# A change to a kernel

A Trainium2 kernel in raw Bass. Each change is traced through the code before it is run; then its result is given, and at the end why.

## The inputs

From the reference program:

~~~python
kernel_name = 'mk_seq_postln_d2_jaxref_r8_2ad373'
~~~

The reference program's inputs, by name, type and shape:

~~~text
L0_attn_x: float32 [1, 1024, 256]
L0_attn_Wq: float32 [16, 256, 16]
L0_attn_bq: float32 [16, 16]
L0_attn_Wk: float32 [16, 256, 16]
L0_attn_bk: float32 [16, 16]
L0_attn_Wv: float32 [16, 256, 16]
L0_attn_bv: float32 [16, 16]
L0_attn_Wo: float32 [256, 256]
L0_attn_bo: float32 [256]
L0_ffn_w_router: float32 [8, 256]
L0_ffn_wg: float32 [8, 128, 256]
L0_ffn_wu: float32 [8, 128, 256]
L0_ffn_wd: float32 [8, 256, 128]
L0_ffn_sw_gate: float32 [512, 256]
L0_ffn_sw_up: float32 [512, 256]
L0_ffn_sw_down: float32 [256, 512]
L0_ffn_gate_w: float32 [1, 256]
L1_attn_wq: float32 [256, 256]
L1_attn_wk: float32 [256, 256]
L1_attn_wv: float32 [256, 256]
L1_attn_wo: float32 [256, 256]
L1_ffn_Wg: float32 [256, 4]
L1_ffn_bg: float32 [4]
L1_ffn_W1: float32 [4, 256, 1024]
L1_ffn_W2: float32 [4, 1024, 256]
~~~

## The kernel

This version passes the check below. Parts that the changes do not touch are left out, as marked.

~~~python
from contextlib import ExitStack
import numpy as np
import concourse.bass as bass
from concourse import mybir
F32 = mybir.dt.float32
F32R = mybir.dt.float32r
BF16 = mybir.dt.bfloat16
U32 = mybir.dt.uint32
ALU = mybir.AluOpType
ACT = mybir.ActivationFunctionType
AX = mybir.AxisListType
P = 128
T = 1024
D = 256
H = 16
HD = D // H
NT = T // P
KD = D // P
HALF = 512
EPS = 1e-5
MASKED = -3.0e38
E0 = 8
I0 = 128
CH = E0 + 512 // I0
CW = 2 * (D // P) * I0 + D
NR0 = E0 + 2
E1 = 4
H1 = 1024
CAP = T // E1
MT1 = H1 // P
C_ID, C_CM, C_CMT, C_T8, C_T4, C_IOTA, C_SLOT, C_TRI, C_TOK, C_REV, C_END = 0, 128, 256, 384, 448, 464, 720, 722, 850, 858, 866
ROWS = 3 * HD
SIDE = P // 2
TOP = SIDE - 2
QUADS = P // (2 * HD)
# ... lines 36 to 41 stand in the diff
        super().__init__()
        self.nc, self.numbers = nc, []
    def __call__(self, name):
        sem = self.enter_context(self.nc.semaphore(name))
        self.numbers.append(sem.num)
        return sem
    def clear(self):
        numbers = sorted(self.numbers)
        starts = [n for n in numbers if n - 1 not in numbers]
        ends = [n + 1 for n in numbers if n + 1 not in numbers]
        with self.nc.Block() as block:
            @block.sync
            def _(sp):
                for start, end in zip(starts, ends):
                    sp.sem_clear(range(start, end))
def product(pe, out, lhs, rhs, first, last):
    (lh, ll), (rh, rl) = lhs, rhs
    pe.matmul(out, lh, rl, start=first, stop=False, skip_group_check=True)
    pe.matmul(out, ll, rh, start=False, stop=False, skip_group_check=True)
    return pe.matmul(out, lh, rh, start=False, stop=last, skip_group_check=True)
def load_and_split(nc, mem, dram):
    with ExitStack() as ctx:
        sem = lambda name: mem["semaphore"](name)
        x_raw = ctx.enter_context(nc.sbuf_tensor("x_raw", [P, KD, T], F32))
        w_raw = ctx.enter_context(nc.sbuf_tensor("w_raw", [P, 4, KD * D], F32))
        consts_in, x_in, w_in = sem("consts_in"), [sem("x0_in"), sem("x1_in")], [sem("w0_in"), sem("w1_in")]
        rest_in = sem("rest_in")
        x_high, w_high, low_done, preset = sem("x_high"), sem("w_high"), sem("low_done"), sem("preset")
        block = ctx.enter_context(nc.Block())
        @block.sync
        def _(sp):
            for k in range(KD):
                sp.dma_start(x_raw[:, k, :], dram["x_t"][:, k, :]).then_inc(x_in[k], 16)
            for n in range(2):
                sp.dma_start(w_raw[:, 2 * n:2 * n + 2, :], dram["w_attn"][:, 2 * n:2 * n + 2, :]).then_inc(w_in[n], 16)
            sp.dma_start(mem["consts"][:, :], dram["consts"]).then_inc(consts_in, 16)
            sp.dma_start(mem["bias_qk"][:, :], dram["bias_qk"]).then_inc(rest_in, 16)
            sp.dma_start(mem["bias_v"][:, :], dram["bias_v"]).then_inc(rest_in, 16)
            sp.dma_start(mem["last_raw"][:, :, :], dram["w_last"]).then_inc(rest_in, 16)
            sp.dma_start(mem["bias_g"][:, :], dram["bias_g"].broadcast_to([P, E1])).then_inc(rest_in, 16)
            sp.wait_ge(rest_in, 16 * 4)
        @block.scalar
        def _(act):
            for k in range(KD):
                act.wait_ge(x_in[k], 16)
                act.activation(mem["xt_h"][:, k, :], x_raw[:, k, :], ACT.Copy).then_inc(x_high, 1)
            for n in range(2):
                w = slice(2 * n, 2 * n + 2)
                act.wait_ge(w_in[n], 16)
                act.activation(mem["wa_h"][:, w, :], w_raw[:, w, :], ACT.Copy).then_inc(w_high, 1)
        @block.gpsimd
# ... lines 93 to 99 stand in the diff
            dve.memset(mem["v_ones"][:, :, :, HD:2 * HD], 1.0).then_inc(preset, 1)
            dve.memset(mem["wide_mask"][:, 0:T - P], 0.0).then_inc(preset, 1)
            dve.memset(mem["eps"][:, :], EPS).then_inc(preset, 1)
            dve.memset(mem["max_parts"][:, :].bitcast(F32), 0.0).then_inc(preset, 1)
            for k in range(KD):
                dve.wait_ge(x_high, k + 1)
                dve.tensor_tensor(mem["xt_l"][:, k, :], x_raw[:, k, :], mem["xt_h"][:, k, :].bitcast(F32),
                                  ALU.subtract).then_inc(low_done, 1)
            for n in range(2):
                w = slice(2 * n, 2 * n + 2)
                dve.wait_ge(w_high, n + 1)
                dve.tensor_tensor(mem["wa_l"][:, w, :], w_raw[:, w, :], mem["wa_h"][:, w, :].bitcast(F32),
                                  ALU.subtract).then_inc(low_done, 1)
            dve.wait_ge(consts_in, 16)
            dve.tensor_copy(mem["wide_mask"][:, T - P:T], mem["consts"][:, C_CM:C_CMT]).then_inc(low_done, 1)
def attention(nc, mem, dram, layer):
    causal, rope = layer == 0, layer == 1
    ps = mem["ps"]
    units = [(t, m, n) for m in range(KD) for t in "qk" for n in range(2)]
    w_o = 9 if rope else 3
# ... lines 120 to 125 stand in the diff
        return NT - 1 - s % NT
    def keys_end(qt):
# ... lines 128 to 133 stand in the diff
        sem = lambda name: mem["semaphore"](f"{name}_{layer}")
        sb = lambda name, shape, dt=F32: ctx.enter_context(nc.sbuf_tensor(f"{name}_{layer}", shape, dt))
        probs = sb("probs", [P, 4, T])
        part_rows = sb("part_rows", [P, 8, T], F32R)
        halves = lambda n: probs[:, n, :].rearrange("p (u c) -> p u c", u=2)
        flat, turned = halves(0), halves(1)
        parts = part_rows[:, :, :].rearrange("p (g l) t -> p g l t", l=2)
        masked_scores = mem["y_sums"][:, 1, :, :]
        tables = probs[:, 2:4, :]
        yt_h, yt_l = part_rows[:, 0:4:2, :], part_rows[:, 1:4:2, :]
        y_raw, normed, inverse = (mem["y_sums"][:, n, :, :] for n in range(3))
        v_ones, row_max = mem["v_ones"], mem["row_max"]
        max_rows = sb("max_rows", [P, 2, 32])
        sums, turned_sums, own = (sb(name, [P, 2, T // QUADS]) for name in ("sums", "turned_sums", "own"))
        own_parts = sb("own_parts", [P, 2, 2, T // QUADS], F32R)
        shared_sums = sb("shared_sums", [P, H // KD * T // P])
        unit_ready, unit_out, high_ready = sem("unit_ready"), sem("unit_out"), sem("high_ready")
        low_ready = [sem("low_ready0"), sem("low_ready1")]
        rope_step = sem("rope_step")
# ... lines 153 to 159 stand in the diff
        group_in, group_done = [sem("group0_in"), sem("group1_in")], sem("group_done")
        group_out, inverse_in = [sem("group0_out"), sem("group1_out")], [sem("inverse0_in"), sem("inverse1_in")]
        group_normed, group_high, group_low = sem("group_normed"), sem("group_high"), sem("group_low")
        own_step, own_stored = sem("own_step"), sem("own_stored")
        ident_ready = sem("ident_ready")
        tables_in = [sem("tables0_in"), sem("tables1_in")]
        o_ready, o_out = sem("o_ready"), sem("o_out")
        norm = NormStage(nc, ctx, mem, f"a{layer}", first_bank=3, source=None if rope else lambda t: out_bank(t))
        mem["first_in"] = [sem("first0_in"), sem("first1_in"), sem("router_in")]
        block = ctx.enter_context(nc.Block())
        def bank(b, a=0, n=HALF):
            return ps[:, b * HALF + a:b * HALF + a + n]
        def stack(name, h, rows):
# ... lines 173 to 179 stand in the diff
            for c in transfers:
                dst = part_rows[rows, 2:4, :].bitcast(F32).rearrange("p l (i c x) -> p c l i x", c=QUADS, x=STRIP)[:, c, :, :, :]
                queue.dma_start(dst, own_parts[c * 2 * HD:c * 2 * HD + HD, h % 2, :, :].bitcast(F32)
                                .rearrange("p l (i x) -> p l i x", x=STRIP)).then_inc(own_stored, 16)
        def out_bank(t):
            return bank(3 + t // 2, t % 2 * D, D)
        def by_strips(a):
            return a.rearrange("p (c i x) -> p c i x", c=QUADS, x=STRIP)
        def by_tokens(a):
            return a.rearrange("p (i c x) -> p c i x", c=QUADS, x=STRIP)
        @block.sync
        def _(sp):
            def load_stacks(h):
                rows, g = slice(h % 8 * HD, (h % 8 + 1) * HD), h // 8 * 2
                q, k = parts[rows, g, :, :].bitcast(F32), parts[rows, g + 1, :, :].bitcast(F32)
                both, third = slice(0, 2 * HD), slice(2 * HD, ROWS)
                for name, into, src in (("q_stack", both, q[:, 0:1, :].broadcast_to([HD, 2, T])), ("k_stack", both, k),
                                        ("q_stack", third, q[:, 1, :]), ("k_stack", third, k[:, 0, :])):
                    sp.dma_start(stack(name, h, into).bitcast(F32), src).then_inc(loaded[h % 4], 16)
            def load_max(h):
                sp.wait_ge(max_ready, h + 1)
                for i in range(4):
                    dst = stack("q_stack", h, slice(TOP, SIDE)).bitcast(F32).rearrange("l (t i c) -> l t i c", i=4, c=32)[:, :, i, :]
                    sp.dma_start(dst, max_rows[32 * i:32 * i + 2 * NT, h % 2, :]).then_inc(max_loaded[h % 4], 16)
            if rope:
                for n in range(2):
                    cols = slice(n * HALF, (n + 1) * HALF)
# ... lines 207 to 222 left out
            def spread_group(g):
                sp.wait_ge(group_out[g], 16)
                for h in range(*GROUPS[g]):
                    rows = slice(h % 8 * HD, (h % 8 + 1) * HD)
                    sp.dma_start(inverse[rows, g, :], dram["sum_rows"][h:h + 1].broadcast_to([HD, T])).then_inc(inverse_in[g], 16)
            for h in range(H):
                if h + 4 < H:
                    sp.wait_ge(st_ready, st_number((h + 1) * NT))
                    load_stacks(h + 4)
                if h + 2 < H:
# ... lines 233 to 242 left out
            store_heads(sp, H - 2, range(QUADS), own_step, 5)
            sp.wait_ge(own_stored, 16 * QUADS)
            sp.wait_ge(group_low, 2)
            raw, r_raw = (chunks_memory if layer == 0 else experts_memory)(mem)
            for n in range(2):
                first = dram["w_chunks0"][n] if layer == 0 else dram["w_experts1"][0, n]
                sp.dma_start(raw[:, n, :], first).then_inc(mem["first_in"][n], 16)
                if n == 0:
                    sp.dma_start(r_raw, dram[f"w_router{layer}"]).then_inc(mem["first_in"][2], 16)
        @block.tensor
        def _(pe):
            def unit(u):
                t, m, n = units[u]
                if u >= 4:
                    pe.wait_ge(unit_out, u - 3)
                cols = slice(n * HALF, (n + 1) * HALF)
                for r, name in enumerate([t, t + "p"][:1 + rope]):
                    for k in range(KD):
                        w = slice(k * D + m * P, k * D + (m + 1) * P)
                        mm = product(pe, bank(2 * (u % 4) + r),
                                     (mem["wa_h"][:, w_at[name], w], mem["wa_l"][:, w_at[name], w]),
                                     (mem["xt_h"][:, k, cols], mem["xt_l"][:, k, cols]), k == 0, k == KD - 1)
                mm.then_inc(unit_ready, 1)
            def project_v(t):
                if t < 2:
                    pe.wait_ge(unit_out, 5)
                else:
                    pe.wait_ge(v_out, t - 1)
                for k in range(KD):
                    toks, w = slice(t * P, (t + 1) * P), slice(k * D, (k + 1) * D)
                    mm = product(pe, bank(t % 2, 0, D), (mem["xt_h"][:, k, toks], mem["xt_l"][:, k, toks]),
                                 (mem["wa_h"][:, w_at["v"], w], mem["wa_l"][:, w_at["v"], w]), k == 0, k == KD - 1)
                mm.then_inc(v_ready, 1)
            def scores(s, n):
                h, qt = s // NT, query_tile(s)
                parts_of = pieces(0, keys_end(qt))
                if n >= len(parts_of):
                    return
                a, b = parts_of[n]
# ... lines 282 to 289 stand in the diff
                    mm.then_inc(scores_ready, 1)
            def idle_scores(s, n):
# ... lines 292 to 298 stand in the diff
                h, kt, at = t // NT, t % NT, st_number(t) + n
                if n >= len(st_pieces(t)):
                    return
                a, b = st_pieces(t)[n]
                if kt == 0 and n == 0:
                    pe.wait_ge(max_loaded[h % 4], 64 * (h // 4 + 1))
                if at >= 3:
                    pe.wait_ge(exp_done, at - 2)
                pe.matmul(bank(at % 3, 0, b - a), stack("k_stack", h, slice(0, SIDE))[:, kt * P:(kt + 1) * P],
                          stack("q_stack", h, slice(0, SIDE))[:, a:b], start=True, stop=True).then_inc(st_ready, 1)
            def times_v(t):
                h, kt = t // NT, t % NT
                first = kt if causal else 0
                if kt == 0 and h:
                    pe.wait_ge(sums_out, h)
                pe.wait_ge(exp_done, st_number(t + 1))
                if causal:
                    pe.wait_ge(masked, t + 1)
                for c in range(QUADS):
                    out = bank(7, h % 2 * (T // QUADS) + first * STRIP, (NT - first) * STRIP)
                    cols = probs[:, t % 4, :].rearrange("p (i c x) -> p c i x", c=QUADS, x=STRIP)[:, c, first:, :]
                    mm = pe.matmul(out[c * 2 * HD:(c + 1) * 2 * HD, :], v_ones[:, h, kt, :], cols,
                                   start=kt == 0, stop=True, skip_group_check=True)
                if kt == NT - 1:
                    mm.then_inc(pv_ready, 1)
            def keep_warm(b, n):
                pe.matmul(bank(b, 0, n), mem["wa_h"][:, 0, 0:P], mem["xt_h"][:, 0, 0:n], start=True, stop=True)
            for u in range(8):
                unit(u)
            for t in range(EARLY_V[layer]):
                project_v(t)
            for s in range(LEAD):
                if s < 2:
                    pe.wait_ge(unit_out, s + 7)
                scores(s, 0)
                scores(s, 1)
                if s + EARLY_V[layer] < NT:
                    project_v(s + EARLY_V[layer])
            pe.wait_ge(v_out, NT)
            for t in range(H * NT):
                for n in range(2):
                    transposed_scores(t, n)
                    if t + LEAD < H * NT:
# ... lines 342 to 352 stand in the diff
                    for part in ("xt_l", "xt_h"):
                        pe.matmul(out_bank(t)[:, k * P:(k + 1) * P], mem[part][:, k, toks], mem["ident_r"][:, :],
                                  start=k == 0 and part == "xt_l" and t % 2 == 0, stop=False, skip_group_check=True)
            def project_out(t, k):
                rows, toks, w = slice(0, P - k * HD), slice(t * P, (t + 1) * P), slice(k * D, (k + 1) * D)
                product(pe, out_bank(t), (yt_h[rows, k, toks], yt_l[rows, k, toks]),
                        (mem["wa_h"][rows, w_o, w], mem["wa_l"][rows, w_o, w]), rope and k == 0 and t % 2 == 0, False)
            def project_last(t):
                n, toks = (H - 1) % 2, slice(t * STRIP, (t + 1) * STRIP)
                for c in range(QUADS):
                    rows = slice(c * 2 * HD, (c + 1) * 2 * HD)
                    mm = pe.matmul(out_bank(t)[rows, :], own[rows, n, toks], mem["last_raw"][rows, layer, :],
                                   start=False, stop=True, skip_group_check=True)
                mm.then_inc(o_ready, 1)
            pe.wait_ge(scores_free, H * NT)
            if not rope:
                pe.wait_ge(ident_ready, 1)
                for t in range(NT):
                    residual(t)
            for g in range(2 if rope else 1):
                tiles = range(4 * g, 4 * g + 4) if rope else range(NT)
                if g == 0:
                    pe.wait_ge(group_low, 1)
                for t in tiles:
                    project_out(t, 0)
                if g == 0:
                    pe.wait_ge(group_low, 2)
# ... lines 380 to 388 left out
        def _(act):
            for u, (t, m, n) in enumerate(units):
                g = u // 2
                act.wait_ge(unit_out, u + 1)
                act.activation(parts[:, g, 0, n * HALF:(n + 1) * HALF], flat[:, u % 2, :], ACT.Copy
# ... lines 394 to 398 left out
            for tile in range(EARLY_V[layer]):
                v_to_sbuf(tile)
            for s in range(LEAD):
                if s + EARLY_V[layer] < NT:
                    v_to_sbuf(s + EARLY_V[layer])
# ... lines 404 to 408 left out
            def take_sums(h):
                act.wait_ge(pv_ready, h + 1)
                if h >= 2:
                    act.wait_ge(sums_written, 32 * (h - 1))
                act.activation(sums[:, h % 2, :], bank(7, h % 2 * (T // QUADS), T // QUADS), ACT.Copy).then_inc(sums_out, 1)
            if not rope:
                act.activation(mem["ident_r"][:, :], mem["consts"][:, C_ID:C_ID + P], ACT.Copy).then_inc(ident_ready, 1)
            act.wait_ge(low_ready[0], 4)
            act.wait_ge(low_ready[1], 4)
            for t in range(H * NT):
                exps(t)
                if t % NT == 1 and t > NT:
                    take_sums(t // NT - 1)
            norm.scalar(act)
        @block.gpsimd
        def _(pool):
            def unit_low(u):
                g, n = u // 2, u % 2
                high, low = [parts[:, g, l, n * HALF:(n + 1) * HALF] for l in range(2)]
                pool.wait_ge(high_ready, u + 1)
                pool.tensor_tensor(low, flat[:, u % 2, :], high.bitcast(F32), ALU.subtract).then_inc(low_ready[u // 4], 1)
            def write_sums(h):
                pool.wait_ge(sums_out, h + 1)
                pool.dma_start(dram["head_sums"][h], sums[:, h % 2, :]).then_inc(sums_written, 16)
                pool.dma_start(dram["sum_rows"][h].rearrange("(c x) -> c x", c=QUADS), sums[HD:P:2 * HD, h % 2, :]
                               ).then_inc(sums_written, 16)
            def load_sums(h):
                pool.wait_ge(sums_written, 32 * (h + 1))
# ... lines 437 to 446 stand in the diff
                    pool.affine_select(block_of, block_of, [[1, P]], ALU.is_ge, 0.0, base=0, channel_multiplier=-1).then_inc(masked, 1)
                if h and kt == 3 and h < H - 1:
                    write_sums(h - 1)
                if h and kt == 6 and h < H - 1:
                    load_sums(h - 1)
        @block.vector
        def _(dve):
            def unit_to_flat(u):
                t, m, n = units[u]
                dve.wait_ge(unit_ready, u + 1)
                if u >= 2:
                    dve.wait_ge(low_ready[(u - 2) // 4], (u - 2) % 4 + 1)
                src, dst = bank(2 * (u % 4)), flat[:, u % 2, :]
                scale = HD ** -0.5 if t == "q" else 1.0
                if not rope:
                    bias = mem["bias_qk"][:, 2 * (t == "k") + m:2 * (t == "k") + m + 1]
                    dve.tensor_scalar(dst, src, bias, scale, ALU.add, ALU.mult).then_inc(unit_out, 1)
                else:
                    cols = slice(n * HALF, (n + 1) * HALF)
                    if u < 2:
                        dve.wait_ge(tables_in[n], 16)
                    dve.scalar_tensor_tensor(out=dst, in0=src, scalar=scale, in1=tables[:, 0, cols],
                                             op0=ALU.mult, op1=ALU.mult).then_inc(rope_step, 1)
                    dve.scalar_tensor_tensor(out=turned[:, u % 2, :], in0=bank(2 * (u % 4) + 1), scalar=scale,
                                             in1=tables[:, 1, cols], op0=ALU.mult, op1=ALU.mult
                                             ).then_inc(rope_step, 1)
                    dve.wait_ge(rope_step, 2 * u + 2)
                    dve.tensor_tensor(dst, dst, turned[:, u % 2, :], ALU.add).then_inc(unit_out, 1)
            def tile_max(s):
                h, qt = s // NT, query_tile(s)
# ... lines 477 to 494 stand in the diff
            def unit_low(u):
                g, n = u // 2, u % 2
                high, low = [parts[:, g, l, n * HALF:(n + 1) * HALF] for l in range(2)]
                dve.wait_ge(high_ready, u + 1)
                dve.tensor_tensor(low, flat[:, u % 2, :], high.bitcast(F32), ALU.subtract).then_inc(low_ready[0], 1)
            for u in range(8):
                unit_to_flat(u)
                if not rope and 1 <= u <= 4:
                    unit_low(u - 1)
            def invert_group(g):
                rows = slice(0, T * (GROUPS[g][1] - GROUPS[g][0]) // 64)
                dve.wait_ge(group_in[g], 16)
# ... lines 507 to 516 stand in the diff
                dve.tensor_tensor(by_tokens(normed[rows, g, :]), by_strips(y_raw[rows, g, :]), by_strips(inverse[rows, g, :]), ALU.mult
                                  ).then_inc(group_normed, 1)
                dve.wait_ge(group_normed, g + 1)
                split(yt_h[rows, g, :], yt_l[rows, g, :], normed[rows, g, :], mem["bias_v"][rows, g:g + 1], group_high, g + 1, group_low)
            def split(high, low, src, bias, high_done, count, low_done):
                if rope:
                    dve.tensor_copy(high, src).then_inc(high_done, 1)
                    dve.wait_ge(high_done, count)
                    dve.tensor_tensor(low, src, high.bitcast(F32), ALU.subtract).then_inc(low_done, 1)
                else:
                    dve.tensor_scalar(high, src, bias, None, ALU.add).then_inc(high_done, 1)
                    dve.wait_ge(high_done, count)
                    dve.scalar_tensor_tensor(out=low, in0=src, scalar=bias, in1=high.bitcast(F32), op0=ALU.add, op1=ALU.subtract
                                             ).then_inc(low_done, 1)
            def own_head(h, src):
                n, count = h % 2, 5 * (h - (H - 2))
                dve.stream_shuffle(turned_sums[:, n, :], src, [HD + i % HD for i in range(2 * HD)]).then_inc(own_step, 1)
                dve.wait_ge(own_step, count + 1)
                dve.reciprocal(turned_sums[:, n, :], turned_sums[:, n, :]).then_inc(own_step, 1)
                dve.wait_ge(own_step, count + 2)
                dve.tensor_tensor(own[:, n, :], src, turned_sums[:, n, :], ALU.mult).then_inc(own_step, 1)
                if h == H - 1:
                    if not rope:
                        dve.wait_ge(own_step, count + 3)
                        dve.tensor_scalar(own[:, n, :], own[:, n, :], mem["bias_v"][:, KD + n:KD + n + 1], None, ALU.add).then_inc(own_step, 1)
                    return
                dve.wait_ge(own_step, count + 3)
# ... lines 544 to 546 left out
            dve.wait_ge(sums_out, H - 1)
            own_head(H - 2, sums[:, (H - 2) % 2, :])
            group(1, slice(0, P - 2 * HD))
            dve.wait_ge(pv_ready, H)
            own_head(H - 1, bank(7, (H - 1) % 2 * (T // QUADS), T // QUADS))
# ... lines 552 to 558 left out
def norm_statistics(dve, stats, mv, rows, t, step, count):
    dve.bn_stats(stats[:, t % 2, :], rows).then_inc(step, 1)
# ... lines 561 to 569 left out
class NormStage:
    def __init__(self, nc, ctx, mem, name, first_bank=4, last=False, source=None):
        self.mem, self.last, self.count, self.first_bank = mem, last, 0, first_bank
        self.source = source or (lambda t: mem["x"][:, t, :])
        sb = lambda n, shape: ctx.enter_context(nc.sbuf_tensor(f"{n}_{name}", shape, F32))
        sem = lambda n: mem["semaphore"](f"{n}_{name}")
# ... lines 576 to 580 left out
        self.turned, self.high, self.low = sem("x_turned"), sem("xt_high"), sem("xt_low")
    def wait_normed(self, engine, tiles):
        engine.wait_ge(self.normed[tiles > 4], tiles if tiles <= 4 else tiles - 4)
    def bank(self, n):
        return self.mem["ps"][:, (self.first_bank + n) * HALF:(self.first_bank + n + 1) * HALF]
# ... lines 586 to 589 left out
    def invert(self, dve, g):
# ... lines 591 to 594 left out
        if g:
            for t in range(4, NT):
                dve.tensor_scalar(self.mem["x"][:, t, :], self.source(t), self.mv[:, t, 0:1], self.rstd[:, t:t + 1],
                                  ALU.subtract, ALU.mult).then_inc(self.normed[1], 1)
            return
        dve.scalar_tensor_tensor(out=self.shift[:, tiles], in0=self.mv[:, tiles, 0], scalar=-1.0, in1=self.rstd[:, tiles],
                                 op0=ALU.mult, op1=ALU.mult).then_inc(self.shift_ready, 1)
    def scalar(self, act):
# ... lines 603 to 612 left out
        if not self.last:
            for n in range(4):
                k, g = n % 2, n // 2
                act.wait_ge(self.turned, n + 1)
                act.activation(self.mem["xt_h"][:, k, g * HALF:(g + 1) * HALF], self.bank(n), ACT.Copy).then_inc(self.high, 1)
# ... lines 618 to 625 left out
    def vector(self, dve):
        self.invert(dve, 1)
        if not self.last:
            for n in range(4):
                k, g = n % 2, n // 2
                dve.wait_ge(self.high, n + 1)
                xh = self.mem["xt_h"][:, k, g * HALF:(g + 1) * HALF]
                dve.tensor_tensor(self.mem["xt_l"][:, k, g * HALF:(g + 1) * HALF], self.bank(n), xh.bitcast(F32),
                                  ALU.subtract).then_inc(self.low, 1)
class Router:
    def __init__(self, nc, ctx, mem, name, columns, turned_bank, out, by_expert=None):
        self.mem, self.e, self.out = mem, columns, out
        sb = lambda n, shape, dt=F32: ctx.enter_context(nc.sbuf_tensor(f"{n}_{name}", shape, dt))
        sem = lambda n: mem["semaphore"](f"{n}_{name}")
        self.by_expert = sb("by_expert", [2 * columns, T])[:, :] if by_expert is None else by_expert
        self.rows = [mem["ps"][0:2 * columns, (turned_bank + n) * HALF:(turned_bank + n + 1) * HALF] for n in range(2)]
# ... lines 642 to 646 left out
    def products(self, pe):
        pe.wait_ge(self.low_ready, 1)
        for n in range(2):
            cols = slice(n * HALF, (n + 1) * HALF)
            for k in range(KD):
                pe.matmul(self.rows[n], self.parts[:, k, :, :].rearrange("p l e -> p (l e)"), self.mem["xt_h"][:, k, cols],
                          start=k == 0, stop=False, skip_group_check=True)
                mm = pe.matmul(self.rows[n][0:self.e, :], self.parts[:, k, 0, :], self.mem["xt_l"][:, k, cols],
# ... lines 655 to 663 left out
    def vector(self, dve, raw):
        dve.wait_ge(self.high_ready, 1)
        dve.tensor_tensor(self.parts[:, :, 1, :], raw.rearrange("p (k e) -> p k e", k=KD), self.parts[:, :, 0, :].bitcast(F32),
                          ALU.subtract).then_inc(self.low_ready, 1)
    def vector_copy(self, dve, n):
        dve.wait_ge(self.product_ready, n + 1)
        dve.tensor_copy(self.by_expert[:, n * HALF:(n + 1) * HALF], self.rows[n]).then_inc(self.product_out, 1)
    def sums(self, first, last):
        return self.out.rearrange("p (t l e) -> p t e l", l=2, e=self.e)[:, :, first:last, :]
class TopTwo:
    def __init__(self, nc, ctx, mem, name, experts, tri):
        self.mem, self.e, self.tri = mem, experts, tri
        sb = lambda n, shape: ctx.enter_context(nc.sbuf_tensor(f"{n}_{name}", shape, F32))
        sem = lambda n: mem["semaphore"](f"{n}_{name}")
# ... lines 678 to 687 left out
    def vector(self, dve):
        e, step = self.e, self.step
        flat = lambda a: a[:, :, :].rearrange("p t (e j) -> p t e j", j=e)
        mine = self.logits[:, :, :].unsqueeze(3).broadcast_to([P, NT, e, e])
# ... lines 692 to 695 left out
        dve.tensor_tensor(flat(self.above), other, mine, ALU.is_gt).then_inc(step, 1)
        dve.tensor_tensor(flat(self.equal), other, mine, ALU.is_equal).then_inc(step, 1)
        dve.wait_ge(step, 1)
        dve.tensor_tensor(self.shifted[:, :, :], self.logits[:, :, :], wide(self.top), ALU.subtract).then_inc(self.shift_ready, 1)
        dve.wait_ge(step, 3)
        dve.tensor_tensor(self.equal[:, :, :], self.equal[:, :, :], tri, ALU.mult).then_inc(step, 1)
# ... lines 702 to 707 left out
        dve.scalar_tensor_tensor(out=self.expd[:, :, :], in0=self.chosen[:, :, :], scalar=2.0, in1=self.expd[:, :, :],
                                 op0=ALU.is_lt, op1=ALU.mult).then_inc(step, 1)
# ... lines 710 to 714 left out
        dve.tensor_tensor(self.weights[:, :, :], self.expd[:, :, :], wide(self.inv), ALU.mult).then_inc(self.done, 1)
def mixture_0(nc, mem, dram):
    ps, x, xt = mem["ps"], mem["x"], (mem["xt_h"], mem["xt_l"])
    with ExitStack() as ctx:
        sem = lambda name: mem["semaphore"](f"{name}_m0")
# ... lines 720 to 723 left out
        gated = sb("gated", [P, 2, HALF])
        hidden = sb("hidden", [P, 2, HALF])
# ... lines 726 to 735 left out
        router = Router(nc, ctx, mem, "m0", NR0, 4, ps[:, 6 * HALF:6 * HALF + 2 * NT * NR0])
# ... lines 737 to 740 left out
        def bank(b):
            return ps[:, b * HALF:(b + 1) * HALF]
        def down_bank(t):
            return ps[:, (4 + t // 2) * HALF + (t % 2) * D:(4 + t // 2) * HALF + (t % 2 + 1) * D]
# ... lines 745 to 753 left out
        def _(pool):
            def low(c, b, w, high, done):
                pool.wait_ge(high, c + 1)
                pool.tensor_tensor(w_l[:, b, w], raw[:, b, w], w_h[:, b, w].bitcast(F32), ALU.subtract).then_inc(done, 1)
            low(0, 0, UPW, up_high, up_low)
            with pool.Fori(0, CH // 2 - 1) as i:
                for b in range(2):
                    low(i * 2 + (b + 1), 1 - b, UPW, up_high, up_low)
                    low(i * 2 + b, b, DNW, dn_high, dn_low)
            low(CH - 1, 1, UPW, up_high, up_low)
            low(CH - 2, 0, DNW, dn_high, dn_low)
            low(CH - 1, 1, DNW, dn_high, dn_low)
            pool.wait_ge(next_high, 1)
            pool.tensor_tensor(mem["wa_l"][:, 4:10, :], w_next[:, :, :], mem["wa_h"][:, 4:10, :].bitcast(F32), ALU.subtract
                               ).then_inc(next_low, 1)
        @block.tensor
        def _(pe):
            def up(c, b):
                pe.wait_ge(up_low, c + 1)
                for n in range(2):
                    pe.wait_ge(hidden_ready, c * 2 + (n + 1))
                    cols = slice(n * HALF, (n + 1) * HALF)
# ... lines 776 to 803 left out
        def _(act):
# ... lines 805 to 809 left out
            def silu(c, b):
                for n in range(2):
# ... lines 812 to 815 left out
                    act.activation(h_h[:, b, n * HALF:(n + 1) * HALF], hidden[:, n, :], ACT.Copy).then_inc(hh_ready, 1)
# ... lines 817 to 848 left out
        def _(dve):
            def multiply(c, b):
                for n in range(2):
                    dve.wait_ge(silu_ready, c * 2 + (n + 1))
                    dve.tensor_tensor(hidden[:, n, :], gated[:, n, :], bank(U + n), ALU.mult).then_inc(hidden_ready, 1)
                    dve.wait_ge(hh_ready, c * 2 + (n + 1))
                    cols = slice(n * HALF, (n + 1) * HALF)
                    dve.tensor_tensor(h_l[:, b, cols], hidden[:, n, :], h_h[:, b, cols].bitcast(F32), ALU.subtract
                                      ).then_inc(hl_ready, 1)
            def add_up(c, b, last=False):
                for t in range(NT):
                    dve.wait_ge(down_ready, c * NT + (t // 2 * 2 + 2))
                    dve.wait_ge(added, c * NT + (t + 1))
                    dve.scalar_tensor_tensor(out=x[:, t, :], in0=down_bank(t), scalar=share[:, t, bass.ds(c, 1)],
                                             in1=x[:, t, :], op0=ALU.mult, op1=ALU.add).then_inc(added, 1)
# ... lines 864 to 897 left out
def mixture_1(nc, mem, dram):
    ps, x, consts = mem["ps"], mem["x"], mem["consts"]
# ... lines 900 to 902 left out
    with ExitStack() as ctx:
        sem = lambda name: mem["semaphore"](f"{name}_m1")
# ... lines 905 to 914 left out
        before_memory = sb("before", [P, NT * (NT + 1) // 2, P], BF16)
# ... lines 916 to 928 left out
        preset, logits_out = sem("preset"), sem("logits_out")
# ... lines 930 to 943 left out
        router = Router(nc, ctx, mem, "m1", E1, 2, ps[:, 0:2 * NT * E1], borrowed(mem, 2 * KD * H1 + KD * E1, T)[0:2 * E1, :])
# ... lines 945 to 947 left out
        def bank(b, a=0, n=HALF):
            return ps[:, b * HALF + a:b * HALF + a + n]
# ... lines 950 to 980 left out
        def _(pool):
            pool.memset(later_mask[:, P:T], 1.0).then_inc(preset, 1)
            pool.memset(ones[:, :], 1.0).then_inc(preset, 1)
            pool.tensor_copy(later_mask[:, 0:P], consts[:, C_TRI:C_TRI + P]).then_inc(preset, 1)
            def weights_low(e, q):
                cols = slice(q * HALF, (q + 1) * HALF)
# ... lines 987 to 991 left out
                pool.tensor_tensor(w_l[:, W_AT(e, 1), cols], raw[:, 1, cols], w_h[:, W_AT(e, 1), cols].bitcast(F32), ALU.subtract
# ... lines 993 to 1021 left out
        def _(act):
# ... lines 1023 to 1025 left out
            def split_piece(e, q):
                cols = slice(q * HALF, (q + 1) * HALF)
# ... lines 1028 to 1039 left out
            act.activation(ident[:, :], consts[:, C_ID:C_ID + P], ACT.Copy).then_inc(preset, 1)
# ... lines 1041 to 1043 left out
            for n in range(2):
                act.wait_ge(turned_ready, n + 1)
                act.activation(part_row[:, n * HALF:(n + 1) * HALF], bank(XG + n)[0:2 * E1, :], ACT.Copy).then_inc(part_row_out, 1)
            split_slots(0)
            for e in range(E1):
                for q in range(NQ):
# ... lines 1050 to 1057 left out
                    act.activation(g_h[:, q * HALF:(q + 1) * HALF], gelu[:, q % 2, :], ACT.Copy).then_inc(gh_ready, 1)
                    if e < LAST:
                        split_piece(e + 1, q)
                    if e == LAST:
                        act.wait_ge(hot_turned, q + 1)
                        act.activation(one_hot_t[:, 0, q // 2, q % 2 * HALF:(q % 2 + 1) * HALF], bank(HOT), ACT.Copy).then_inc(hot_t_out, 1)
# ... lines 1064 to 1075 left out
        def _(pe):
            router.products(pe)
            router.turn(pe)
            def keep_warm(n):
                for _ in range(n):
                    pe.matmul(bank(UP), xt[0][:, 0, 0:P], xt[0][:, 0, 0:HALF], start=True, stop=True)
            def row(e):
                if e == 0:
                    pe.wait_ge(picked, 1)
                for n in range(2):
                    if e == 0:
                        pe.wait_ge(part_row_out, n + 1)
                    mm = pe.matmul(bank(ROW + n), pick[:, e:e + 1].broadcast_to([2 * E1, P]), part_row[:, n * HALF:(n + 1) * HALF],
# ... lines 1089 to 1138 left out
            pe.wait_ge(preset, 4)
# ... lines 1140 to 1201 left out
        def _(dve):
            def weights_low(e):
                at = W_AT(e, 0)
                dve.wait_ge(w_high[0], e + 1)
                dve.tensor_tensor(w_l[:, at, :], raw[:, 0, :], w_h[:, at, :].bitcast(F32), ALU.subtract).then_inc(w_low[0], 1)
# ... lines 1207 to 1210 left out
            for n in range(2):
                tiles = slice(4 * n, 4 * n + 4)
                dve.wait_ge(xh_ready, n + 1)
                dve.tensor_tensor(x_l[:, tiles, :], x[:, tiles, :], x_h[:, tiles, :].bitcast(F32), ALU.subtract).then_inc(xl_ready, 1)
# ... lines 1215 to 1226 left out
            dve.tensor_tensor(p_l, top.weights[:, :, :], p_h.bitcast(F32), ALU.subtract).then_inc(parts_ready, 1)
# ... lines 1228 to 1231 left out
            dve.wait_ge(preset, 4)
            def compare(e, first, last):
                if first == 0:
# ... lines 1235 to 1237 left out
                for a in range(first, last):
                    dve.scalar_tensor_tensor(out=before(a), in0=ps[:, ROW * HALF + a * P:ROW * HALF + T], scalar=score[:, a, e:e + 1],
                                             in1=later_mask[:, 0:T - a * P], op0=ALU.is_le, op1=ALU.mult,
                                             accum_out=behind[:, a:a + 1]).then_inc(before_ready, 1)
            def assign(e):
                dve.wait_ge(before_ready, NT * (e + 1))
                dve.tensor_tensor(base[:, :], consts[:, C_REV:C_REV + NT], behind[:, :], ALU.subtract).then_inc(base_ready, 1)
# ... lines 1245 to 1255 left out
            def split_slots(e):
                dve.wait_ge(xgh_ready, e + 1)
                dve.tensor_tensor(xg_l[:, :, :], bank(XG).rearrange("p (k s) -> p k s", k=KD), xg_h[:, :, :].bitcast(F32),
                                  ALU.subtract).then_inc(xgl_ready, 1)
            def scale(e, b):
                dve.wait_ge(down_ready, e + 1)
                dve.wait_ge(p_ready, e + 1)
                dve.tensor_tensor(scaled[:, b, :, :], bank(DOWN).rearrange("p (s d) -> p s d", s=ST),
                                  p_slot[:, e % 2, :].unsqueeze(2).broadcast_to([P, ST, D]), ALU.mult).then_inc(scaled_ready, 1)
            def split_result(e, b, at):
                dve.wait_ge(yh_ready, at + 1)
                dve.tensor_tensor(y_parts[1][:, at, :, :], scaled[:, b, :, :], y_parts[0][:, at, :, :].bitcast(F32), ALU.subtract
# ... lines 1268 to 1274 left out
            for e in range(E1):
                if e == 0:
                    assign(1)
                for q in range(NQ):
                    n = NQ * e + q
                    dve.wait_ge(gh_ready, n + 1)
                    cols = slice(q * HALF, (q + 1) * HALF)
                    dve.tensor_tensor(g_l[:, cols], gelu[:, q % 2, :], g_h[:, cols].bitcast(F32), ALU.subtract
# ... lines 1283 to 1298 left out
def program(nc, dram):
    dram = dict(dram)
    dram["sum_rows"] = nc.dram_tensor("sum_rows", (H, T), F32, kind="Internal").ap()
    dram["x_rows"] = nc.dram_tensor("x_rows", (T, D), F32, kind="Internal").ap()
    dram["x_sum"] = nc.dram_tensor("x_sum", (T, D), F32, kind="Internal").ap()
    dram["head_sums"] = nc.dram_tensor("head_sums", (H, P, T // QUADS), F32, kind="Internal").ap()
    with ExitStack() as ctx:
        def sb(c, name, shape, dt=F32):
            return c.enter_context(nc.sbuf_tensor(name, shape, dt))
        mem = {
            "ps": ctx.enter_context(nc.psum_tensor("ps", [P, 8 * HALF], F32)),
# ... lines 1310 to 1312 left out
            "y_sums": sb(ctx, "y_sums", [P, 3, KD, T]),
# ... lines 1314 to 1317 left out
        with ExitStack() as heads:
            mem |= {
# ... lines 1320 to 1327 left out
                "k_stack": sb(heads, "k_stack", [P, 2, T], F32R),
                "v_ones": sb(heads, "v_ones", [P, H, NT, 2 * HD]),
                "row_max": sb(heads, "row_max", [P, 2, NT]),
                "max_parts": sb(heads, "max_parts", [P, 32], F32R),
# ... lines 1332 to 1367 left out
def kernel(**inputs):
# ... lines 1369 to 1373 left out
    swap = np.arange(D).reshape(H, HD)
# ... lines 1375 to 1379 left out
    own_bias = [np.tile(np.concatenate([a["L0_attn_bv"].reshape(H, HD)[h], np.zeros(HD, np.float32)]), QUADS) for h in (H - 2, H - 1)]
# ... lines 1381 to 1402 left out
    dram = {k: nc.dram_tensor(f"in_{k}", v.shape, F32, kind="ExternalInput").ap() for k, v in arrays.items()}
    dram["out"] = nc.dram_tensor("out", (T, D), F32, kind="ExternalOutput").ap()
# ... lines 1405 to 1407 left out
~~~

## The check

Each version is built for the chip and then run in the instruction-level simulator with its race detector on. The run must end, and the outputs must be finite and agree with the reference within bounds. A version can fail by a data race, a semaphore race, a deadlock, NaN or inf, wrong values, a read of memory that it has not written, or a refusal by the build. The simulator fills memory that was never written with NaN and refuses most reads of bytes that still belong to an earlier tile.

## Change 1, to the kernel above

~~~diff
--- before.py
+++ after.py
@@ -36,6 +36,7 @@
 STRIP = P // QUADS
 EARLY_V = (5, 0)
 LEAD = 16
+V_AFTER = ((2, 3, 5, 5, 7, 8, 9, 9), (2, 3, 4, 5, 6, 7, 8, 9))
 GROUPS = ((0, H // 2), (H // 2, H - 2))
 class Semaphores(ExitStack):
     def __init__(self, nc):
@@ -93,7 +94,7 @@
         def _(pool):
             for side in range(2):
                 rows = slice(side * SIDE + 32, (side + 1) * SIDE)
-                pool.memset(mem["k_stack"][rows, :, :].bitcast(F32), 1.0).then_inc(preset, 1)
+                pool.memset(mem["k_stack"][rows, :, :].bitcast(F32), -1.0).then_inc(preset, 1)
                 pool.memset(mem["q_stack"][rows, :, :].bitcast(F32), 0.0).then_inc(preset, 1)
         @block.vector
         def _(dve):
@@ -120,6 +121,8 @@
     w_at = {"q": 4, "qp": 5, "k": 6, "kp": 7, "v": 8} if rope else {"q": 0, "k": 1, "v": 2}
     def pieces(a, b):
         return [(c, min(c + HALF, b)) for c in range(a, b, HALF)]
+    def due(t):
+        return [tile for tile in range(max(t - NT, 0), min(t + 1, H * NT)) if tile // NT * NT + V_AFTER[layer][tile % NT] == t]
     def first_query(kt):
         return kt * P if causal else 0
     def query_tile(s):
@@ -128,6 +131,14 @@
         return (qt + 1) * P if causal else T
     def st_pieces(t):
         return pieces(first_query(t % NT), T)
+    def first_of(s):
+        return sum(len(pieces(0, keys_end(query_tile(i)))) for i in range(s % NT))
+    def last_in_banks(s):
+        mine = {(first_of(s) + n) % 4 for n in range(len(pieces(0, keys_end(query_tile(s)))))}
+        for old in range(s - 1, -1, -1):
+            if mine & {(first_of(old) + n) % 4 for n in range(len(pieces(0, keys_end(query_tile(old)))))}:
+                return old + 1
+        return 0
     def st_number(t):
         return (t // NT) * sum(len(st_pieces(i)) for i in range(NT)) + sum(len(st_pieces(i)) for i in range(t % NT))
     with ExitStack() as ctx:
@@ -153,7 +164,8 @@
         v_ready, v_out = sem("v_ready"), sem("v_out")
         loaded = [sem(f"loaded{j}") for j in range(4)]
         max_loaded = [sem(f"max_loaded{j}") for j in range(4)]
-        scores_ready, scores_free, fin, max_ready = sem("scores_ready"), sem("scores_free"), sem("fin"), sem("max_ready")
+        scores_ready, scores_free, max_ready = sem("scores_ready"), sem("scores_free"), sem("max_ready")
+        max_high, max_low = sem("max_high"), sem("max_low")
         st_ready, exp_done, masked = sem("st_ready"), sem("exp_done"), sem("masked")
         pv_ready, sums_out, sums_written = sem("pv_ready"), sem("sums_out"), sem("sums_written")
         stored = [sem("y_stored0"), sem("y_stored1")]
@@ -173,7 +185,8 @@
             side, slot = h % 4 // 2, h % 2
             return mem[name][side * SIDE + rows.start:side * SIDE + rows.stop, slot, :]
         def scores_bank(s, a, b):
-            return ps[:, (3 + 2 * (s % 2)) * HALF + a:(3 + 2 * (s % 2)) * HALF + b]
+            first = 3 + first_of(s) % 4
+            return ps[:, first * HALF + a:first * HALF + b]
         def store_heads(queue, h, transfers, signal, count):
             rows = slice(h % 8 * HD, (h % 8 + 1) * HD)
             queue.wait_ge(signal, count)
@@ -282,8 +295,8 @@
                 if n == 0:
                     if s % NT == 0:
                         pe.wait_ge(loaded[h % 4], 64 * (h // 4 + 1))
-                    if s >= 2:
-                        pe.wait_ge(scores_free, s - 1)
+                    if last_in_banks(s):
+                        pe.wait_ge(scores_free, last_in_banks(s))
                 mm = pe.matmul(scores_bank(s, a, b), stack("q_stack", h, slice(0, TOP))[:, qt * P:(qt + 1) * P],
                                stack("k_stack", h, slice(0, TOP))[:, a:b], start=True, stop=True)
                 if n == len(parts_of) - 1:
@@ -292,7 +305,7 @@
                 h, qt = s // NT, query_tile(s)
                 if n < len(pieces(0, keys_end(qt))):
                     a, b = pieces(0, keys_end(qt))[n]
-                    pe.wait_ge(scores_free, min(s - 1, H * NT))
+                    pe.wait_ge(scores_free, min(last_in_banks(s), H * NT))
                     pe.matmul(scores_bank(s, a, b), stack("q_stack", h, slice(0, TOP))[:, qt * P:(qt + 1) * P],
                               stack("k_stack", h, slice(0, TOP))[:, a:b], start=True, stop=True)
             def transposed_scores(t, n):
@@ -342,11 +355,11 @@
                         scores(t + LEAD, n)
                     elif causal:
                         idle_scores(t + LEAD, n)
-                if t >= 3 and t % 2:
-                    times_v(t - 3)
-                    times_v(t - 2)
-            times_v(H * NT - 2)
-            times_v(H * NT - 1)
+                for tile in due(t):
+                    times_v(tile)
+            for t in range(H * NT, H * NT + NT):
+                for tile in due(t):
+                    times_v(tile)
             def residual(t):
                 toks = slice(t * P, (t + 1) * P)
                 for k in range(KD):
@@ -437,10 +450,21 @@
                 src = dram["head_sums"][h].rearrange("(c n d) x -> n d c x", c=QUADS, d=HD)
                 dst = y_raw[h % 8 * HD:(h % 8 + 1) * HD, h // 8, :].rearrange("p (c x) -> p c x", c=QUADS)
                 pool.dma_start(dst, src[0]).then_inc(stored[h // 8], 16)
+            def split_max(h):
+                high, low = mem["max_parts"][:, 0:NT], mem["max_parts"][:, NT:2 * NT]
+                pool.wait_ge(scores_free, (h + 1) * NT)
+                if h:
+                    pool.wait_ge(max_ready, h)
+                pool.tensor_copy(high, row_max[:, h % 2, :]).then_inc(max_high, 1)
+                pool.wait_ge(max_high, h + 1)
+                pool.tensor_tensor(low, row_max[:, h % 2, :], high.bitcast(F32), ALU.subtract).then_inc(max_low, 1)
             for u in range(0 if rope else 4, 8):
                 unit_low(u)
+            split_max(0)
             for t in range(H * NT):
                 h, kt = t // NT, t % NT
+                if kt == 1 and h + 1 < H:
+                    split_max(h + 1)
                 if causal:
                     pool.wait_ge(exp_done, st_number(t) + 1)
                     block_of = probs[:, t % 4, kt * P:(kt + 1) * P]
@@ -477,18 +501,14 @@
                 end = keys_end(qt)
                 dve.wait_ge(scores_ready, s + 1)
                 if causal:
+                    if s >= 2:
+                        dve.wait_ge(scores_free, s - 1)
                     dve.tensor_tensor_reduce(masked_scores[:, s % 2, 0:end], scores_bank(s, 0, end), mem["wide_mask"][:, T - end:T], 1.0, MASKED,
                                              ALU.add, ALU.max, row_max[:, h % 2, qt:qt + 1]).then_inc(scores_free, 1)
                 else:
                     dve.tensor_reduce(row_max[:, h % 2, qt:qt + 1], scores_bank(s, 0, end), AX.X, ALU.max).then_inc(scores_free, 1)
-            def finish_max(h):
-                high, low = mem["max_parts"][:, 0:NT], mem["max_parts"][:, NT:2 * NT]
-                dve.wait_ge(scores_free, (h + 1) * NT)
-                dve.tensor_scalar(high, row_max[:, h % 2, :], -1.0, None, ALU.mult).then_inc(fin, 1)
-                dve.wait_ge(fin, 2 * h + 1)
-                dve.scalar_tensor_tensor(out=low, in0=row_max[:, h % 2, :], scalar=-1.0, in1=high.bitcast(F32),
-                                         op0=ALU.mult, op1=ALU.subtract).then_inc(fin, 1)
-                dve.wait_ge(fin, 2 * h + 2)
+            def turn_max(h):
+                dve.wait_ge(max_low, h + 1)
                 if h >= 2:
                     dve.wait_ge(max_loaded[(h - 2) % 4], 64 * ((h - 2) // 4 + 1))
                 dve.transpose(max_rows[:, h % 2, :], mem["max_parts"][:, :].bitcast(F32)).then_inc(max_ready, 1)
@@ -507,10 +527,14 @@
                 dve.reciprocal(shared_sums[rows, :], shared_sums[rows, :]).then_inc(group_done, 1)
             for h in range(H):
                 for s in range(h * NT, (h + 1) * NT):
+                    if s % NT == 0 and h >= 2:
+                        dve.wait_ge(max_low, h - 1)
                     tile_max(s)
-                finish_max(h)
+                    if s % NT == 2 and h:
+                        turn_max(h - 1)
                 if h == 12:
                     invert_group(0)
+            turn_max(H - 1)
             def group(g, rows):
                 dve.wait_ge(stored[g], 16 * (rows.stop // HD))
                 dve.wait_ge(inverse_in[g], 16 * (rows.stop // HD))
~~~

### Trace

**Step 1. The hunks in order.**
- `V_AFTER` is added: per layer, the offset at which each `times_v` is issued.
- The `k_stack` preset goes from 1.0 to -1.0.
- `due`, `first_of` and `last_in_banks` are added.
- `fin` goes, and `max_high` and `max_low` come.
- `scores_bank` takes `3 + first_of(s) % 4` in place of `3 + 2 * (s % 2)`.
- `scores` and `idle_scores` wait on `last_in_banks(s)`.
- `times_v` is issued by `due(t)`, with a tail loop.
- `split_max` on gpsimd writes `max_parts`.
- `tile_max` gains a wait. `turn_max` replaces `finish_max` and moves to after tile 2 of the next head.

**Step 2. Do the new banks stay inside 3..6 and contiguous?** In layer 0, `query_tile` gives 7..0, so the piece counts are 2,2,2,2,1,1,1,1. `first_of` is 0,2,4,6,8,9,10,11, or 0,2,0,2,0,1,2,3 mod 4. Each two-piece tile starts at 0 or 2, so it covers banks 3-4 or 5-6. One-piece tiles use 3,4,5,6. Layer 1 has two pieces every time and keeps the old alternation. No tile reaches bank 7, where the PV sums lie.

**Step 3. Can TensorE write a bank that VectorE still reads?** `last_in_banks` gives:
- s=2 → 1, s=3 → 2
- s=4 → 3 (tile 2 used bank 3), s=5 → 3
- s=6 → 4, s=7 → 4
- s=8 → 6 (tiles 4 and 5 had banks 3 and 4)
- s=9 → 8, s=10 → 9

`scores_free` rises once per tile on VectorE, so each count covers every older user as well. For idle tiles, s=128 waits for 126, and tiles 124 and 125 were the last in banks 3 and 4. s=129 waits for 128, and later ones are capped there. The first two tiles keep `unit_out` 7 and 8, and their banks 3-4 and 5-6 are unchanged. No collision results.

**Step 4. `masked_scores[:, s % 2]`.** PE no longer guarantees that tile s-2 is finished when tile s becomes ready. The new `dve.wait_ge(scores_free, s - 1)` does. Tile s=4, whose PE wait is 3, shows the form: VectorE itself waits for 3, which is tile 2. The slot is safe.

**Step 5. Is every `times_v` issued once and in order?** In layer 0, tiles 0..7 are due at 2,3,5,5,7,8,9,9.
- t=9 searches tiles 1..9 and finds 6 and 7.
- t=10 finds tile 8.
- t=128 finds 125, and t=129 finds 126 and 127.

In layer 1 everything is due at +2, so 126 comes at 128 and 127 at 129. The order rises, so `start=kt == 0` of head h follows all of head h-1. The clearing of has_written bits over the shared bank 7 therefore hurts no open group.

**Step 6. The four `probs` slots.** `exps(t)` overwrites slot t % 4. Its body is left out. A printed signal that covers an ordinary `times_v` is a later `st_ready`; the Trainium skill's TensorE page says matmuls complete in program order. So `times_v(j)` is covered if it is issued before `transposed_scores(j+4)`, which means at j+3 or earlier. The layer 0 offsets minus j are 2,2,3,2,3,3,3,2, and layer 1 has 2 everywhere. The old code reached j+3 too. This closes on the same bound.

**Step 7. Waits inside `times_v`.** The last tile of head h-1 is issued at t=8h+1. ACT takes `exps(8h+1)` and then `take_sums(h-1)`, waiting for `pv_ready` h. PE has issued `transposed_scores(8h+1)` before that `times_v`, so ACT reaches it. Tile 8h is issued at 8h+2 and waits for `sums_out` h, which then comes. For h=1, tile 7 goes at 9, `take_sums(0)` runs at 9 and tile 8 goes at 10. There is no cycle, and bank 7 has no PE writer while ACT reads it.

**Step 8. Sign of the maximum.** Earlier q rows 62-63 held -max parts and met k rows of 1.0. Now `split_max` stores +high and +low, and the k rows are -1.0. The product is again -max. Rows 48..61 have q = 0.0, so -1.0 adds nothing, and rows 32..47 are overwritten by the third stack part. High goes to an F32R view through a copy, and low is the remainder. The values agree.

**Step 9. Buffers of the maximum.**
- `max_parts`: `split_max(h)` waits `max_ready` h, so transpose h-1 is done reading. `max_high` orders high before low. `turn_max` waits `max_low` h+1, which follows both writes. Columns 16..31 were preset.
- `row_max`: pool waits `scores_free` 8(h+1). Head h's first tile waits `max_low` h-1, so split h-2 is done reading the same half.
- `max_rows`: `turn_max` waits for the load of h-2.

Operands are SBUF only, so gpsimd may take them. Each wait is met by one engine's increments.

**Step 10. Deadlock through pool.** `split_max(h+1)` at pool t=8h+1 waits for tile 8h+15, whose scores PE issues at t=8h-1. It also waits for `turn_max(h)`, which follows tile 8h+10 (PE t=8h-6). `turn_max(h)` needs `split_max(h)` at pool t=8h-7, which needs exps up to 8h-8 at most, tile 8h+7 and `turn_max(h-1)`. PE at t=8h needs that `turn_max(h)`, and nothing in this chain needs PE beyond 8h-1.

First trip: `split_max(0)` waits 8, `turn_max(0)` comes after tile 10, and all 16 lead tiles are issued before `transposed_scores(0)`. Scores 15 needs only count 12.

Last trip: `split_max(15)` at pool t=113 waits 128. Scores 127 is issued at PE t=111, `turn_max(15)` follows, and head 15 starts at t=120. The chain is free of a cycle.

**Step 11. Does sync's order break it?** `load_max(1)` now needs tile 18, hence head 2's stack. `turn_max(12)` now falls after `invert_group(0)`. Whether sync loads stacks 0..3 before `load_max(1)`, and where it (or another queue) fills `group_in[0]`, stands in lines left out. Head 7's sums are written at pool t=67, long before tile 103, so early data exists. The printed lines show no cycle. This remains the one open place.

**Step 12. Weighing.** No printed line gives a race, a lost tile or a wrong sign. The riskiest new access is gpsimd's write of `max_parts` against VectorE's transpose, closed by `pool.wait_ge(max_ready, h)` and `dve.wait_ge(max_low, h + 1)`. Next comes the bank reuse, closed by `last_in_banks`. The remaining doubt is a hang through unseen sync order. The forecast is that the version passes.

Verdict before the run: it passes the check (chance of passing: 83 in 100).

### Result

The version passed the check. It also gave the right result on a Trainium2 chip.

## Why change 1 passed

A near version failed with a data race:

~~~text
RaceCondition: Single-core race (core 0)
WRITE(y_sums) without proper synchronization with prior op WRITE(y_sums) which is DVE instruction #28, but this WRITE is only synchronized with DVE instructions through #27.
[cut]
~~~

From that version to this one:

~~~diff
--- before.py
+++ after.py
@@ -323,6 +323,6 @@
                 h, kt = t // NT, t % NT
                 first = kt if causal else 0
-                if kt == 0 and h >= 2:
-                    pe.wait_ge(sums_out, h - 1)
+                if kt == 0 and h:
+                    pe.wait_ge(sums_out, h)
                 pe.wait_ge(exp_done, st_number(t + 1))
                 if causal:
@@ -502,4 +502,6 @@
                 dve.wait_ge(scores_ready, s + 1)
                 if causal:
+                    if s >= 2:
+                        dve.wait_ge(scores_free, s - 1)
                     dve.tensor_tensor_reduce(masked_scores[:, s % 2, 0:end], scores_bank(s, 0, end), mem["wide_mask"][:, T - end:T], 1.0, MASKED,
                                              ALU.add, ALU.max, row_max[:, h % 2, qt:qt + 1]).then_inc(scores_free, 1)
~~~

The easiest place to break was `masked_scores[:, s % 2, 0:end]`, a two-slot scratch in `y_sums`. In the causal layer the new `last_in_banks(s)` makes TensorE wait only for the last user of the tile's PSUM banks.

Tile 5 has `first_of` 9, so it takes bank 4. Tile 2 used that bank last, so the wait is for 3. Tile 5 writes scratch slot 1, which tile 3 wrote, and a count of 3 does not cover tile 3. The gap recurs at tile 6 (wait 4, needs 5), tile 7 (4, needs 6) and tile 8 (6, needs 7).

The line that keeps it right is `dve.wait_ge(scores_free, s - 1)` under `if s >= 2:`. For tile 5 it waits for 4, which includes tile 3.

The near version lacks that wait. Its message names two `y_sums` writes, ordered only through #27 when #28 is needed. Likely #28 is tile 3 and #27 is tile 2; the message does not name the tiles.

The rule is the message's, that two writes to the same bytes on VectorE need proper synchronization between them; a wait or an explicit drain gives it. It agrees with the VectorE page of the Trainium skill, which gives queue order no completion guarantee for a read after a write.

The trace in hindsight. The forecast was right. Step 4 decided it: it saw that the looser TensorE wait no longer protects the scratch slot, and it named the line that does.

Step 4's example, tile 4, is a weak one: its TensorE wait is already 3, so the added line first matters at tile 5, where the wait is 3 and 4 is needed.

Step 6 rested on the left-out body of `exps`, and step 11 on the left-out order of the sync queue and the filling of `group_in[0]`. The pass settles step 11's open doubt about a hang, and the simulator found no race on the `probs` slots of step 6.

To carry over. When a change loosens a PSUM bank wait, look for other buffers, such as a two-slot SBUF scratch, that the old wait also protected. Compare the new count with the slot's needed count at each tile, above all where the bank pattern stops following the slot pattern.
